# A two-layer decoder with linear attention, selective scan and cross attention

A Trainium2 kernel in Tile, and a series of changes to it. Each change is traced through the code, then its result is given.

The kernel carries four batches of 512 tokens through linear attention (`stage_A`), a selective scan (`stage_M`, `stage_G`), ternary feed-forward, attention over batches, cross attention (`stage_X`) and a table-weight feed-forward (`stage_F1`). TensorE multiplies float32r high and low parts with three products per pair, while VectorE, ScalarE and GpSimd do splits, activations and norms. Tiles come from tagged pools with fixed slot counts; `psm` holds four `mm` tiles and `psa` four accumulators, which together are the eight PSUM banks that the Trainium skill's page "PSUM — Partial Sum Buffer" gives a partition. `stage_A` and `stage_F1` are Python generators that the main code interleaves, and `fill` pops `unit_KV` closures that write keys, values and key norms to DRAM for `stage_X`. Tile derives the semaphores from tile accesses, so what the kernel must supply is a code order in which every tile is written before it is read and every slot can be freed.

## The inputs

The reference program's inputs, by name, type and shape:

~~~text
x: float32 [4, 512, 512]
ctx_1024: float32 [4, 512, 256]
L0_attn_q_w: float32 [512, 512]
L0_attn_q_b: float32 [512]
L0_attn_k_w: float32 [512, 512]
L0_attn_k_b: float32 [512]
L0_attn_v_w: float32 [512, 512]
L0_attn_v_b: float32 [512]
L0_attn_o_w: float32 [512, 512]
L0_attn_o_b: float32 [512]
L0_xattn_in_proj_w: float32 [512, 256]
L0_xattn_conv_w: float32 [512, 1, 4]
L0_xattn_conv_b: float32 [512]
L0_xattn_x_proj_w: float32 [48, 512]
L0_xattn_dt_proj_w: float32 [512, 16]
L0_xattn_dt_proj_b: float32 [512]
L0_xattn_A_log: float32 [512, 16]
L0_xattn_D: float32 [512]
L0_ffn_w_fc: float32 [1280, 512]
L0_ffn_w_proj: float32 [512, 1280]
L1_attn_weight_qkv: float32 [768, 512]
L1_attn_weight_proj: float32 [512, 512]
L1_xattn_Wq: float32 [512, 2048]
L1_xattn_Wk: float32 [256, 2048]
L1_xattn_Wv: float32 [256, 2048]
L1_xattn_Wo: float32 [2048, 512]
L1_xattn_gq: float32 [128]
L1_xattn_gk: float32 [128]
L1_ffn_lut: float32 [16]
L1_ffn_gate_idx: int32 [1376, 512]
L1_ffn_up_idx: int32 [1376, 512]
L1_ffn_down_idx: int32 [512, 1376]
~~~

## The kernel

This version passes the check below. Parts that the changes do not touch are left out, as marked.

~~~python
from collections import deque
from contextlib import ExitStack
import numpy as np
import concourse.bass as bass
import concourse.tile as tile
from concourse import mybir
from concourse.masks import make_identity
from concourse._compat import with_exitstack
F32 = mybir.dt.float32
F32R = mybir.dt.float32r
I32 = mybir.dt.int32
AF = mybir.ActivationFunctionType
ALU = mybir.AluOpType
AX = mybir.AxisListType
NB = 4
T = 512
D = 512
SP_QUADS = (
    (-2.321687378756357, 0.43240706918640565),
    (-1.4247363777333693, 2.702104908211726),
    (-0.0822521082478041, 3.2574703000495675),
    (1.0093577039499766, 1.1060629067889431),
)
SP_LEAD = 0.005232681294100975
FILL = dict(pre=(1, 1, 1, 1), mid=(2, 2, 1, 1), qkv=(1, 1, 0, 0), out=((1, 1), (1, 1), (0, 0), (0, 0)), rms=(1, 1, 0, 0))
F1_IN = (None, None, 0, 1)
LUT_AT = 2
MAGIC = 1597463040.0
SQ128 = 11.313708498984761
@with_exitstack
def decoder_kernel(ctx: ExitStack, tc: tile.TileContext, a: dict, out: bass.AP):
    nc = tc.nc
    V, S, G, PE, DM = nc.vector, nc.scalar, nc.gpsimd, nc.tensor, nc.sync
    def pool(name, bufs, **kw):
        return ctx.enter_context(tc.tile_pool(name=name, bufs=bufs, **kw))
    cpool = pool("c", 1)
    psa = pool("psa", 1, space=bass.MemoryType.PSUM)
    psm = pool("psm", 4, space=bass.MemoryType.PSUM)
    dram = pool("dr", 1, space=bass.MemoryType.DRAM)
    sb = pool("sb", 2)
    def mm_ps():
        return psm.tile([128, 512], F32, tag="mm", name="mmps")
    def tile2(tag, bufs, dt=F32, shape=(128, 512)):
        return sb.tile(list(shape), dt, tag=tag, name=tag, bufs=bufs)
    def tmp():
        return tile2("tmp", 5)
    ident = cpool.tile([128, 128], F32, name="ident")
    make_identity(nc, ident[:])
    ones32 = cpool.tile([128, 32], F32, name="ones32")
    V.memset(ones32[:], 1.0 / 128)
    onesN = cpool.tile([128, 128], F32, name="onesN")
    V.memset(onesN[:], 1.0)
    ones2 = cpool.tile([128, 128], F32R, name="ones2")
    V.tensor_copy(ones2[:], onesN[:])
    mask32 = cpool.tile([128, 128], F32, name="mask32")
    V.memset(mask32[:], 0.0)
    mask4 = cpool.tile([128, 4], F32, name="mask4")
    V.memset(mask4[:], 0.0)
    for j in range(4):
        V.memset(mask32[32 * j:32 * j + 32, 32 * j:32 * j + 32], 1.0)
        V.memset(mask4[32 * j:32 * j + 32, j:j + 1], 1.0)
    def cload(name, shape):
        t = cpool.tile(list(shape), F32, name="c_" + name)
        DM.dma_start(t[:], a[name])
        return t
    conv_w = cload("conv_w", (128, 4, 4))
    conv_b = cload("conv_b", (128, 4))
    dtb = cload("dt_b", (128, 4))
    Dp = cload("Dp", (128, 4))
    V.tensor_scalar(Dp[:], Dp[:], 0.5, None, ALU.mult)
    Aneg = cload("A_log", (128, 64))
    S.activation(Aneg[:], Aneg[:], AF.Exp)
    V.tensor_scalar(Aneg[:], Aneg[:], -1.0, None, ALU.mult)
    xpw = cload("x_projT", (128, 4, 128))
    bq = cload("q_b", (128, 4))
    xsc = cpool.tile([128, 1], F32, name="xsc")
    V.memset(xsc[:], 0.5)
    V.tensor_reduce(xsc[0:32, :], ident[0:32, 16:32], AX.X, ALU.add)
    V.tensor_scalar(xsc[0:32, :], xsc[0:32, :], -0.25, 0.5, ALU.mult, ALU.add)
    nbq = cpool.tile([128, 4], F32, name="nbq")
    V.tensor_scalar(nbq[:], bq[:], -1.0, None, ALU.mult)
    spc = cpool.tile([128, 4], F32, name="spc")
    for i, (qa, _) in enumerate(SP_QUADS):
        V.memset(spc[:, i:i + 1], qa)
    browt = cpool.tile([66, 512], F32R, name="browt")
    dtw = cload("dt_projT", (128, 128))
    brow = {}
    dA = []
    NDA = 2
    for i in range(NDA):
        t = cpool.tile([128, 2, 512], F32, name=f"dA{i}")
        G.memset(t[:, :, 0:1], 0.0)
        dA.append(t)
    dA_i = [0]
    gqk = cpool.tile([128, 1], F32, name="gqk")
    nguard = cpool.tile([128, 1], F32, name="nguard")
    lutb = cpool.tile([128, 16], F32, name="lutb")
    lutd = cpool.tile([128, 8], F32, name="lutd")
    def consts_brow():
        for bi, nm in enumerate(("k_b", "v_b", "o_b")):
            p0 = 32 * bi
            r0 = tmp()
            hi, lo = tile2("hh", 3, F32R), tile2("hl", 3, F32R)
            DM.dma_start(r0[0:1, :], a[nm])
            V.tensor_copy(hi[0:1, :], r0[0:1, :])
            V.tensor_tensor(lo[0:1, :], r0[0:1, :], hi[0:1, :], ALU.subtract)
            DM.dma_start(browt[p0:p0 + 1, :].bitcast(F32), hi[0:1, :].bitcast(F32))
            DM.dma_start(browt[p0 + 1:p0 + 2, :].bitcast(F32), lo[0:1, :].bitcast(F32))
            brow[nm] = (ones2[p0:p0 + 2, :], browt[p0:p0 + 2, :])
    def consts_late():
        gq = cload("gq", (128, 1))
        gk = cload("gk", (128, 1))
        V.tensor_tensor(gqk[:], gq[:], gk[:], ALU.mult)
        DM.dma_start(lutb[:], a["lut"].broadcast_to([128, 16]))
        lv = lutb[:].rearrange("p (j two) -> p j two", two=2)
# ... lines 116 to 124 left out
    def dscr(name, shape, dt=F32):
        return dram.tile(list(shape), dt, name="d_" + name, tag="d_" + name)
    NCH = dict(q_w=4, k_w=4, v_w=4, o_w=4, in_w=2, wq_a=4, wkv_a=2, wp_a=4,
# ... lines 128 to 134 left out
    wsc["ctx"] = [dscr(f"ctx{c}", (128, 2, 512)) for c in range(8)]
    x1_d = [[dscr(f"x1_{b}_{k}", (128, 512)) for k in range(4)] for b in range(NB)]
    xs_d = [[dscr(f"xs_{b}_{k}", (128, 512)) for k in range(4)] for b in range(NB)]
    xo_d = [[dscr(f"xo_{b}_{k}", (128, 512)) for k in range(4)] for b in range(NB)]
    bc_d = [dscr(f"bc{b}", (32, 512)) for b in range(NB)]
    K_d = [[dscr(f"K{b}_{h}", (128, 2, 512)) for h in range(16)] for b in range(NB)]
    V_d = [[[dscr(f"V{b}_{g}_{k}", (128, 4, 129)) for k in range(4)] for g in range(4)] for b in range(NB)]
    sk_d = [[dscr(f"sk{b}_{g}", (4, 512)) for g in range(4)] for b in range(NB)]
    sq_d = [[dscr(f"sq{b}_{g}", (4, 512)) for g in range(4)] for b in range(NB)]
    rq_d = [[dscr(f"rq{b}_{g}", (4, 512)) for g in range(4)] for b in range(NB)]
    kv_d = [[dscr(f"kv{b}_{k}", (128, 256)) for k in range(4)] for b in range(NB)]
    def split_raw(src, hi, lo, p=128):
        raw = tile2("xe", 2)
        DM.dma_start(raw[:p], src)
        S.copy(hi, raw[:p])
        G.tensor_tensor(lo, raw[:p], hi, ALU.subtract)
    have = set()
    def wload(name, c, p=128, w=512, keep=True):
        t = sb.tile([128, 2, w], F32R, tag="wst", name="wst", bufs=6)
        if (name, c) in have or name in ("gate", "up", "down", "gateL", "upL", "downL"):
            DM.dma_start(t[:p].bitcast(F32), wsc[name][c])
        else:
            split_raw(a[name][c], t[:p, 0, :], t[:p, 1, :], p)
            if keep:
                G.dma_start(wsc[name][c], t[:p].bitcast(F32))
                have.add((name, c))
        return t
    tern = {}
    def tern_stats(name):
        acc = cpool.tile([128, 10], F32, name="ta_" + name)
# ... lines 165 to 168 left out
        s1 = cpool.tile([128, 1], F32, name="ts_" + name)
# ... lines 170 to 172 left out
        m = cpool.tile([128, 3], F32, name="tm_" + name)
# ... lines 174 to 177 left out
    def tern_scale():
        s = cpool.tile([128, 1], F32, name="tsc")
        mf, mp = tern["fc"], tern["pj"]
        V.tensor_tensor(s[:], mf[:, 0:1], mf[:, 0:1], ALU.mult)
        V.tensor_tensor(s[:], s[:], mp[:, 0:1], ALU.mult)
        tern["all"] = s
    def tern_prep(name):
        m = tern[name]
        for c in range(10):
            for o in (0, 256):
                q = sb.tile([128, 256], F32, tag="l_leaf", name="l_leaf", bufs=4)
                lt = sb.tile([128, 256], F32, tag="l_bit", name="l_bit", bufs=4)
                raw = q[:]
                DM.dma_start(raw, a[name][c][:, o:o + 256])
                V.tensor_scalar(lt[:], raw, m[:, 2:3], None, ALU.is_lt)
                V.scalar_tensor_tensor(q[:], raw, m[:, 1:2], lt[:], ALU.is_gt, ALU.subtract)
                G.dma_start(wsc[name][c][:, o:o + 256], q[:])
    def tern_load(name, c):
        q = tile2("pt", 4, F32R)
        DM.dma_start(q[:].bitcast(F32), wsc[name][c])
        return q
    def prep_lut(name, c, p=128, w=512):
        hw = w // 2
        for o in (0, hw):
            bits = []
            for k in range(4):
                bits.append(sb.tile([128, 256], I32, tag="l_bit", name="l_bit", bufs=4))
# ... lines 205 to 209 left out
            for j in range(8):
                t = sb.tile([128, 256], F32, tag="l_leaf", name="l_leaf", bufs=4)
# ... lines 212 to 215 left out
                    G.tensor_scalar(t[:p, :hw], bits[0][:p, :hw], lutd[:p, j:j + 1],
                                    lutb[:p, 2 * j:2 * j + 1], ALU.mult, ALU.add)
                cur = (t, 0)
                while st and st[-1][1] == cur[1]:
                    lo_t, lev = st.pop()
                    V.copy_predicated(lo_t[:p, :hw], bits[lev + 1][:p, :hw], cur[0][:p, :hw])
                    cur = (lo_t, lev + 1)
                st.append(cur)
            w_t = st[0][0]
            hl = sb.tile([128, 2, 256], F32R, tag="l_hl", name="l_hl", bufs=1)
            S.copy(hl[:p, 0, :hw], w_t[:p, :hw])
            G.tensor_tensor(hl[:p, 1, :hw], w_t[:p, :hw], hl[:p, 0, :hw], ALU.subtract)
            G.dma_start(wsc[name][c][:, :, o:o + hw], hl[:p, :, :hw].bitcast(F32))
    def mm3(ps, lh, ll, rh, rl, start, stop):
        PE.matmul(ps, lh, rh, start=start, stop=False)
        PE.matmul(ps, lh, rl, start=False, stop=False)
        PE.matmul(ps, ll, rh, start=False, stop=stop)
    def rsqrt(src, w, eps, post=None):
        m = sb.tile([128, 16], F32, tag="rs_m", name="rs_m", bufs=3)
        hv = sb.tile([128, 16], F32, tag="rs_h", name="rs_h", bufs=3)
        y = sb.tile([128, 16], F32, tag="rs_y", name="rs_y", bufs=4)
        t = sb.tile([128, 16], F32, tag="rs_t", name="rs_t", bufs=3)
        it = sb.tile([128, 16], I32, tag="rs_i", name="rs_i", bufs=3)
        V.tensor_scalar(m[:, :w], src, eps, None, ALU.add)
        V.tensor_scalar(hv[:, :w], m[:, :w], -0.5, None, ALU.mult)
        V.tensor_scalar(it[:, :w], m[:, :w].bitcast(I32), 1, None, ALU.logical_shift_right)
        V.tensor_scalar(y[:, :w].bitcast(I32), it[:, :w], -1.0, MAGIC, ALU.mult, ALU.add)
        for i in range(3):
            V.tensor_tensor(t[:, :w], y[:, :w], y[:, :w], ALU.mult)
            V.tensor_tensor(t[:, :w], t[:, :w], hv[:, :w], ALU.mult)
            V.scalar_tensor_tensor(y[:, :w], t[:, :w], 1.5, y[:, :w], ALU.add, ALU.mult)
        if post is not None:
            V.tensor_scalar(y[:, :w], y[:, :w], post, None, ALU.mult)
        return y
    def ln_stats(mv, k, x):
        st = sb.tile([128, 6], F32, tag="bst", name="bst", bufs=4)
        V.bn_stats(st[:], x)
        V.bn_aggr(mv[:, k, :], st[:])
    def new_mv():
        return sb.tile([128, 4, 2], F32, tag="mv", name="mv", bufs=3)
    def ln_apply(x, mv, k, r, eng):
        if eng is V:
            V.tensor_scalar(x, x, mv[:, k, 0:1], r[:, k:k + 1], ALU.subtract, ALU.mult)
        else:
            nm = sb.tile([128, 1], F32, tag="nm", name="nm", bufs=4)
            V.scalar_tensor_tensor(nm[:], mv[:, k, 0:1], -1.0, r[:, k:k + 1], ALU.mult, ALU.mult)
            if eng is S:
                S.activation(x, x, AF.Identity, scale=r[:, k:k + 1], bias=nm[:])
            else:
                G.tensor_scalar(x, x, r[:, k:k + 1], nm[:], ALU.mult, ALU.add)
    def layernorm(xr, engs=(None, None, None, None)):
        mv = new_mv()
        for tb in range(4):
            ln_stats(mv, tb, xr[:, tb, :])
        r = rsqrt(mv[:, :, 1], 4, 1e-5)
        for tb in range(4):
            ln_apply(xr[:, tb, :], mv, tb, r, engs[tb] or V)
    def ln1(x):
        mv = new_mv()
        ln_stats(mv, 0, x)
        r = rsqrt(mv[:, 0:1, 1], 1, 1e-5)
        ln_apply(x, mv, 0, r, V)
    def new_xT():
        h = sb.tile([128, 4, 512], F32R, tag="xTh", name="xTh", bufs=1)
        l = sb.tile([128, 4, 512], F32R, tag="xTl", name="xTl", bufs=1)
        return h, l
    def transpose_split(src, h, l):
        ps = mm_ps()
        for fb in range(4):
            PE.transpose(ps[:, fb * 128:(fb + 1) * 128], src[:, fb * 128:(fb + 1) * 128], ident[:])
        pv = ps[:].rearrange("p (f t) -> p f t", f=4)
        S.copy(h, pv)
        V.tensor_tensor(l, pv, h, ALU.subtract)
    def to_xT(src):
        h, l = new_xT()
        for tb in range(4):
            ts = slice(tb * 128, tb * 128 + 128)
            transpose_split(src(tb), h[:, :, ts], l[:, :, ts])
        return h, l
    def accs():
        return [psa.tile([128, 512], F32, tag=f"acc{i}", name=f"acc{i}") for i in range(4)]
    fillers = deque()
    def fill(n=1):
        for _ in range(n):
            if fillers:
                fillers.popleft()()
    ow = []
    def load_ow():
        for kb in range(4):
            if kb < 2:
                t = tile2("kt", 2, F32R, (128, 2, 512))
                hi, lo = t[:, 0, :], t[:, 1, :]
            else:
                hi, lo = tile2("qh", 2, F32R)[:], tile2("ql", 2, F32R)[:]
            split_raw(a["o_w"][kb], hi, lo)
            ow.append((hi, lo))
    def stage_A(b):
        h, l = new_xT()
        for kb in range(4):
            raw = tmp()
            DM.dma_start(raw[:], a["xT"][b, kb])
            S.copy(h[:, kb, :], raw[:])
            G.tensor_tensor(l[:, kb, :], raw[:], h[:, kb, :], ALU.subtract)
        qp = []
        for ob in range(4):
            w = wload("q_w", ob)
            ps = mm_ps()
            for kb in range(4):
                ks = slice(kb * 128, kb * 128 + 128)
                mm3(ps[:], w[:, 0, ks], w[:, 1, ks], h[:, kb, :], l[:, kb, :], kb == 0, kb == 3)
            t, e = tile2("qg", 6), tmp()
            S.activation(e[:], ps[:], AF.Relu, scale=-1.0, bias=nbq[:, ob:ob + 1])
            S.activation(e[:], e[:], AF.Exp, scale=-1.0)
            S.activation(t[:], ps[:], AF.Relu, bias=bq[:, ob:ob + 1])
            G.tensor_tensor(t[:], t[:], e[:], ALU.add)
            qp.append(t)
            yield
        kw = [wload("k_w", kb) for kb in range(4)]
        kp = []
        for tb in range(4):
            ts = slice(tb * 128, tb * 128 + 128)
            ps = mm_ps()
            PE.matmul(ps[:], *brow["k_b"], start=True, stop=False)
            for kb in range(4):
                mm3(ps[:], h[:, kb, ts], l[:, kb, ts], kw[kb][:, 0, :], kw[kb][:, 1, :], False, kb == 3)
            t, e = tile2("pt", 4), tmp()
            S.activation(e[:], ps[:], AF.Relu, scale=-1.0)
            S.activation(e[:], e[:], AF.Exp, scale=-1.0)
            V.scalar_tensor_tensor(t[:], ps[:], 0.0, e[:], ALU.max, ALU.add)
            kp.append(t)
            yield
        vw = [wload("v_w", kb) for kb in range(4)]
        vv = []
        for tb in range(4):
            ts = slice(tb * 128, tb * 128 + 128)
            ps = mm_ps()
            PE.matmul(ps[:], *brow["v_b"], start=True, stop=False)
            for kb in range(4):
                mm3(ps[:], h[:, kb, ts], l[:, kb, ts], vw[kb][:, 0, :], vw[kb][:, 1, :], False, kb == 3)
            t = tile2("sq", 4, shape=(128, 4, 129))
            S.copy(t[:, :, 0:128], ps[:].rearrange("p (g e) -> p g e", g=4))
            G.memset(t[:, :, 128:129], 1.0)
            vv.append(t)
            yield
        kvt = tile2("vh", 2, shape=(128, 4, 132))
        kvm = [kvt[:, g, :] for g in range(4)]
        for g in range(4):
            ps = mm_ps()
            gs = slice(g * 128, g * 128 + 128)
            for tb in range(4):
                PE.matmul(ps[:, 0:129], kp[tb][:, gs], vv[tb][:, g, :], start=tb == 0, stop=tb == 3)
            t = kvm[g]
            V.tensor_tensor(t[:, 0:128], ps[:, 0:128], mask32[:], ALU.mult)
            V.tensor_scalar(t[:, 128:132], mask4[:], ps[:, 128:129], None, ALU.mult)
        yield
        prev = None
        for tb in range(5):
            nxt = None
            if tb < 4:
                ts = slice(tb * 128, tb * 128 + 128)
                at = tmp()
                for hf in range(2):
                    ps = mm_ps()
                    for g2 in range(2):
                        g = 2 * hf + g2
                        PE.matmul(ps[:, g2 * 132:g2 * 132 + 132], qp[g][:, ts], kvm[g], start=True, stop=True)
                    pv = ps[:, 0:264].rearrange("p (g e) -> p g e", g=2)
                    rz = sb.tile([128, 2, 4], F32, tag="A_rz", name="A_rz", bufs=4)
                    V.tensor_scalar(rz[:], pv[:, :, 128:132], 1e-6, None, ALU.add)
                    V.reciprocal(rz[:], rz[:])
                    V.tensor_tensor(
                        at[:, hf * 256:hf * 256 + 256].rearrange("p (g h d) -> p g h d", g=2, h=4),
                        pv[:, :, 0:128].rearrange("p g (h d) -> p g h d", h=4),
                        rz[:].unsqueeze(3).broadcast_to([128, 2, 4, 32]), ALU.mult)
                nxt = (tb, at)
            if prev is not None:
                ptb, pat = prev
                ah, al = tile2("hh", 3, F32R, (128, 4, 128)), tile2("hl", 3, F32R, (128, 4, 128))
                transpose_split(pat[:], ah[:], al[:])
                xt = tile2("on", 2)
                DM.dma_start(xt[:], a["x_tok"][b][:, ptb, :])
                ps = mm_ps()
                PE.matmul(ps[:], *brow["o_b"], start=True, stop=False)
                for kb in range(4):
                    mm3(ps[:], ah[:, kb, :], al[:, kb, :], ow[kb][0], ow[kb][1], False, kb == 3)
                V.tensor_tensor(xt[:], ps[:], xt[:], ALU.add)
                ln1(xt[:])
# ... lines 403 to 406 left out
    def units_MP(b):
        st = {}
        def start():
            st["u"] = sb.tile([128, 4, 512], F32, tag="M_u", name="M_u", bufs=1)
            st["dt"] = sb.tile([128, 4, 512], F32, tag="M_dt", name="M_dt", bufs=1)
            st["v"] = sb.tile([128, 4, 512], F32, tag="M_v", name="M_v", bufs=1)
            mst[b] = st
        def conv(d2):
            if d2 == 0:
                start()
            u = st["u"]
            ct = [wload("ctx", 2 * b + kb) for kb in range(2)]
            w = [wload("in_w", kb) for kb in range(2)]
            for db in (2 * d2, 2 * d2 + 1):
                dsl = slice(db * 128, db * 128 + 128)
                ps = mm_ps()
                for kb in range(2):
                    mm3(ps[:], w[kb][:, 0, dsl], w[kb][:, 1, dsl], ct[kb][:, 0, :], ct[kb][:, 1, :],
                        kb == 0, kb == 1)
                pad = tile2("rms", 1, shape=(128, 516))
                G.memset(pad[:, 0:3], 0.0)
                S.copy(pad[:, 3:515], ps[:])
                c = tmp()
                V.tensor_scalar(c[:], pad[:, 0:512], conv_w[:, db, 0:1], conv_b[:, db:db + 1], ALU.mult, ALU.add)
                for j in range(1, 4):
                    V.scalar_tensor_tensor(c[:], pad[:, j:j + 512], conv_w[:, db, j:j + 1], c[:], ALU.mult, ALU.add)
                th = tmp()
                S.activation(th[:], c[:], AF.Tanh, scale=0.5)
                V.scalar_tensor_tensor(u[:, db, :], th[:], 1.0, c[:], ALU.add, ALU.mult)
        def xproj():
            u = st["u"]
            ps = mm_ps()
            for db in range(4):
                PE.matmul(ps[:], xpw[:, db, :], u[:, db, :], start=db == 0, stop=db == 3)
            xd = tile2("M_xd", 1)
            S.activation(xd[:], ps[:], AF.Identity, scale=xsc[:])
            DM.dma_start(bc_d[b][0:16, :], xd[16:32, :])
            DM.dma_start(bc_d[b][16:32, :], xd[48:64, :])
            st["xd"] = xd
        def dtp(db):
            u, dt, v, xd = st["u"], st["dt"], st["v"], st["xd"]
            dsl = slice(db * 128, db * 128 + 128)
            ps = mm_ps()
            rs = slice(32 * db, 32 * db + 16)
            PE.matmul(ps[:], dtw[rs, :], xd[rs, :], start=True, stop=True)
            e, acc = tmp(), tmp()
            S.activation(e[:], ps[:], AF.Abs, bias=dtb[:, db:db + 1])
            S.activation(e[:], e[:], AF.Exp, scale=-1.0)
            V.tensor_scalar(dt[:, db, :], ps[:], dtb[:, db:db + 1], 0.0, ALU.add, ALU.max)
            for i, (_, qb) in enumerate(SP_QUADS):
                q = tmp()
                S.activation(q[:], e[:], AF.Square, bias=spc[:, i:i + 1])
                V.scalar_tensor_tensor(acc[:], q[:], qb, e[:] if i == 0 else acc[:], ALU.add, ALU.mult)
            V.scalar_tensor_tensor(dt[:, db, :], acc[:], SP_LEAD, dt[:, db, :], ALU.mult, ALU.add)
            G.tensor_tensor(v[:, db, :], u[:, db, :], dt[:, db, :], ALU.mult)
            G.tensor_scalar(u[:, db, :], u[:, db, :], Dp[:, db:db + 1], 0.0, ALU.mult, ALU.add)
        return [lambda: conv(0), lambda: conv(1), xproj] + [lambda db=db: dtp(db) for db in range(4)]
    def stage_M(b):
        y, dt, v = mst[b]["u"], mst[b]["dt"], mst[b]["v"]
        for n2 in range(8):
            Bt = sb.tile([128, 2, 512], F32, tag="M_BC", name="M_BC", bufs=3)
            Ct = sb.tile([128, 2, 512], F32, tag="M_BC", name="M_BC", bufs=3)
            DM.dma_start(Bt[:], bc_d[b][2 * n2:2 * n2 + 2, :].rearrange("(o n) t -> o n t", o=1).broadcast_to([128, 2, 512]))
            DM.dma_start(Ct[:], bc_d[b][16 + 2 * n2:18 + 2 * n2, :].rearrange("(o n) t -> o n t", o=1).broadcast_to([128, 2, 512]))
            for db in range(4):
                da = dA[dA_i[0] % NDA]
                dA_i[0] += 1
                for j in range(2):
                    n = 2 * n2 + j
                    S.activation(da[:, j, 1:512], dt[:, db, 1:512], AF.Exp, scale=Aneg[:, db * 16 + n:db * 16 + n + 1])
                s = sb.tile([128, 2, 512], F32, tag="M_s", name="M_s", bufs=2)
                V.tensor_tensor(s[:], v[:, db:db + 1, :].broadcast_to([128, 2, 512]), Bt[:], ALU.mult)
                sf = s[:].rearrange("p n t -> p (n t)")
                V.tensor_tensor_scan(sf, da[:].rearrange("p n t -> p (n t)"), sf, 0.0, ALU.mult, ALU.add)
                V.tensor_tensor(s[:], s[:], Ct[:], ALU.mult)
                G.tensor_tensor(y[:, db, :], s[:, 0, :], y[:, db, :], ALU.add)
                G.tensor_tensor(y[:, db, :], s[:, 1, :], y[:, db, :], ALU.add)
    def stage_G(b):
        y = mst[b]["u"]
        xr = sb.tile([128, 4, 512], F32, tag="xr", name="xr", bufs=1)
        for k in range(4):
            DM.dma_start(xr[:, k, :], x1_d[b][k])
        for db in range(4):
            sg = tmp()
            S.activation(sg[:], xr[:, db, :], AF.Tanh, scale=0.5)
            V.scalar_tensor_tensor(sg[:], sg[:], 1.0, xr[:, db, :], ALU.add, ALU.mult)
            V.scalar_tensor_tensor(y[:, db, :], sg[:], 0.5, y[:, db, :], ALU.mult, ALU.mult)
        for lb in range(4):
            ps = mm_ps()
            for db in range(4):
                PE.transpose(ps[:, db * 128:db * 128 + 128], y[:, db, lb * 128:lb * 128 + 128], ident[:])
            V.tensor_tensor(xr[:, lb, :], ps[:], xr[:, lb, :], ALU.add)
        layernorm(xr, (V, S, V, G))
        return xr
# ... lines 501 to 534 left out
    def stage_L1A_qkv(b, xr):
# ... lines 536 to 539 left out
        for tb in range(4):
# ... lines 541 to 553 left out
            S.copy(own[:, tb % 2, :], psk[:, 0:256])
            if b < NB - 1:
                S.dma_start(kv_d[b][tb], own[:, tb % 2, :])
            qs.append((q, own[:, tb % 2, :]))
        return qs
    def load_kv(b, tb):
        kvs = []
        for j in range(b):
            if (tb * b + j) % 2 == 0:
                kvl[0] = tile2("qg", 6, shape=(128, 2, 256))
            t = kvl[0][:, (tb * b + j) % 2, :]
            DM.dma_start(t, kv_d[j][tb])
            kvs.append(t)
        return kvs
    kvl = [None]
    def stage_L1A_att(b, tbs, qs):
        n, m = b + 1, len(tbs)
        kvs = [load_kv(b, tb) + [qs[tb][1]] for tb in tbs]
        sc = sb.tile([128, 2, 4, 16], F32, tag="L_sc", name="L_sc", bufs=2)
# ... lines 573 to 579 left out
        mx = sb.tile([128, 2, 16], F32, tag="L_mx", name="L_mx", bufs=2)
        sm = sb.tile([128, 2, 16], F32, tag="L_sm", name="L_sm", bufs=2)
        def over_j(dst, op):
            if n == 1:
                V.tensor_copy(dst[:, :m, :], sc[:, :m, 0, :])
            else:
                V.tensor_tensor(dst[:, :m, :], sc[:, :m, 0, :], sc[:, :m, 1, :], op)
                for j in range(2, n):
                    V.tensor_tensor(dst[:, :m, :], dst[:, :m, :], sc[:, :m, j, :], op)
# ... lines 589 to 607 left out
    def stage_L1A_out(b, tbs, os_, xr):
        ohl = []
        for o in os_:
            oh, ol = tile2("hh", 3, F32R, (128, 4, 128)), tile2("hl", 3, F32R, (128, 4, 128))
            transpose_split(o[:], oh[:], ol[:])
            ohl.append((oh, ol))
        wp = [wload("wp_a", kb) for kb in range(4)]
        for tb, (oh, ol) in zip(tbs, ohl):
            ps = mm_ps()
            for kb in range(4):
                mm3(ps[:], oh[:, kb, :], ol[:, kb, :], wp[kb][:, 0, :], wp[kb][:, 1, :], kb == 0, kb == 3)
            V.tensor_tensor(xr[:, tb, :], ps[:], xr[:, tb, :], ALU.add)
    def rms_rows(sqs, dst):
        ps = mm_ps()
        for j in range(4):
            PE.matmul(ps[32 * j:32 * j + 32, :], ones32[:], sqs[j][:], start=True, stop=True)
        t = tile2("rms", 1)
        S.copy(t[:], ps[:])
        S.dma_start(dst, t[0:128:32, :])
    def unit_KV(b, g):
# ... lines 628 to 630 left out
        for hd in range(4):
# ... lines 632 to 637 left out
            sqs.append(sq)
            kt = tile2("kt", 2, F32R, (128, 2, 512))
            S.copy(kt[:, 0, :], ps[:])
            V.tensor_tensor(kt[:, 1, :], ps[:], kt[:, 0, :], ALU.subtract)
            DM.dma_start(K_d[b][4 * g + hd], kt[:].bitcast(F32))
        wv = [wload("Wv", 2 * g + kb) for kb in range(2)]
        for kvb in range(4):
# ... lines 645 to 652 left out
            if kvb == 0:
                rms_rows(sqs, sk_d[b][g])
    def units_KV(b):
        return [lambda g=g: unit_KV(b, g) for g in range(4)]
    LOOK = 6
    def stage_X(b, xr, hook=None):
# ... lines 659 to 663 left out
        def proj(i):
# ... lines 665 to 676 left out
            if hd == 3:
                rms_rows([sqs[4 * g + j] for j in range(4)], sq_d[b][g])
                cq = sb.tile([128, 16], F32, tag="cq", name="cq", bufs=2)
# ... lines 680 to 682 left out
                ck = sb.tile([128, 16], F32, tag="ck", name="ck", bufs=2)
                DM.dma_start(ck[:], sk_d[b][g][:].rearrange("h (k p) -> p (h k)", p=128))
                rk = sb.tile([128, 16], F32, tag="rk", name="rk", bufs=3)
                V.tensor_copy(rk[:], rsqrt(ck[:], 16, 1e-5, post=1.0 / SQ128)[:])
                rks[g] = rk
        def norm(i):
            g, hd = i // 4, i % 4
            rb = tile2("rb", 2)
            DM.dma_start(rb[:], rq_d[b][g][hd:hd + 1, :].broadcast_to([128, 512]))
            t = qg.pop(i)
            V.tensor_tensor(t[:], t[:], rb[:], ALU.mult)
            qh, ql = tile2("qh", 2, F32R), tile2("ql", 2, F32R)
            S.copy(qh[:], t[:])
            G.tensor_tensor(ql[:], t[:], qh[:], ALU.subtract)
            qn[i] = (qh, ql)
        def score(i):
            g, hd = i // 4, i % 4
            kt = tile2("kt", 2, F32R, (128, 2, 512))
            DM.dma_start(kt[:].bitcast(F32), K_d[b][i])
            qh, ql = qn.pop(i)
            pt = []
            for kvb in range(4):
                ks = slice(kvb * 128, kvb * 128 + 128)
                ps = mm_ps()
                mm3(ps[:], kt[:, 0, ks], kt[:, 1, ks], qh[:], ql[:], True, True)
                p = tile2("pt", 4)
                S.activation(p[:], ps[:], AF.Exp, scale=rks[g][:, 4 * hd + kvb:4 * hd + kvb + 1], bias=nguard[:])
                pt.append(p)
            return pt
        def pv(i, pt):
# ... lines 713 to 717 left out
            for q2 in range(2):
# ... lines 719 to 725 left out
                rz = sb.tile([128, 2, 1], F32, tag="X_rz", name="X_rz", bufs=4)
# ... lines 727 to 730 left out
        def trn(on):
            oh, ol = tile2("hh", 3, F32R, (128, 4, 128)), tile2("hl", 3, F32R, (128, 4, 128))
            transpose_split(on[:], oh[:], ol[:])
            return oh, ol
        def wo(i, o2):
            oh, ol = o2
            w = wload("Wo", i)
            for tb in range(4):
                mm3(acc[tb][:], oh[:, tb, :], ol[:, tb, :], w[:, 0, :], w[:, 1, :], i == 0, i == 15)
        for i in range(4):
            proj(i)
        fill(FILL["rms"][b])
        for i in range(4, LOOK):
            proj(i)
        norm(0)
        on = None
        for i in range(16):
            pt = score(i)
            o2 = trn(on) if i else None
            if i + LOOK < 16:
                proj(i + LOOK)
            if i + 1 < 16:
                norm(i + 1)
            if hook is not None and i == 11:
                hook()
            if i:
                wo(i - 1, o2)
            on = pv(i, pt)
        wo(15, trn(on))
        return acc
    def stage_X_end(b, acc):
        for tb in range(4):
            t = tile2("xe", 2)
            DM.dma_start(t[:], xs_d[b][tb])
            V.tensor_tensor(t[:], acc[tb][:], t[:], ALU.add)
            ln1(t[:])
            DM.dma_start(xo_d[b][tb], t[:])
    def stage_F1(b):
        def get(tb):
            t = tile2("xe", 2)
            DM.dma_start(t[:], xo_d[b][tb])
            return t[:]
        h, l = to_xT(get)
        yield
        acc = accs()
        prev = None
        for c in range(12):
            nxt = None
            if c < 11:
                last = c == 10
                m = 96 if last else 128
                sfx, cc = ("L", 0) if last else ("", c)
                pss = []
                for nm in ("gate", "up"):
                    w = wload(nm + sfx, cc, w=4 * m)
                    ps = mm_ps()
                    for kb in range(4):
                        ks = slice(kb * m, kb * m + m)
                        mm3(ps[:m, :], w[:, 0, ks], w[:, 1, ks], h[:, kb, :], l[:, kb, :], kb == 0, kb == 3)
                    pss.append(ps)
                s = tmp()
                S.activation(s[:m, :], pss[0][:m, :], AF.Tanh, scale=0.5)
                V.scalar_tensor_tensor(s[:m, :], s[:m, :], 1.0, pss[0][:m, :], ALU.add, ALU.mult)
                V.tensor_tensor(s[:m, :], s[:m, :], pss[1][:m, :], ALU.mult)
                hh, hl = tile2("hh", 3, F32R), tile2("hl", 3, F32R)
                S.copy(hh[:m, :], s[:m, :])
                V.tensor_tensor(hl[:m, :], s[:m, :], hh[:m, :], ALU.subtract)
                nxt = (hh, hl, wload("down" + sfx, cc, p=m), m)
            if prev is not None:
                hh, hl, wd, m = prev
                for tb in range(4):
                    ts = slice(tb * 128, tb * 128 + 128)
                    mm3(acc[tb][:], hh[:m, ts], hl[:m, ts], wd[:m, 0, :], wd[:m, 1, :], c == 1, c == 11)
            prev = nxt
            yield
        if b == NB - 1:
            xr = sb.tile([128, 4, 512], F32, tag="xr", name="xr", bufs=1)
            for tb in range(4):
                DM.dma_start(xr[:, tb, :], xo_d[b][tb])
            for tb in range(4):
                V.scalar_tensor_tensor(xr[:, tb, :], acc[tb][:], 0.5, xr[:, tb, :], ALU.mult, ALU.add)
            layernorm(xr, (V, S, G, V))
            ts_ = [xr[:, tb, :] for tb in range(4)]
        for tb in range(4):
            if b < NB - 1:
                t = tile2("xe", 2)
                DM.dma_start(t[:], xo_d[b][tb])
                V.scalar_tensor_tensor(t[:], acc[tb][:], 0.5, t[:], ALU.mult, ALU.add)
                ln1(t[:])
                src = t[:]
            else:
                src = ts_[tb]
            DM.dma_start(out[b * 512 + tb * 128:b * 512 + tb * 128 + 128, :], src)
    mp = deque(units_MP(0))
    consts_brow()
    gens = stage_A(0)
    for i in range(13):
        next(gens)
        if mp and i >= 1:
            mp.popleft()()
    load_ow()
    consts_late()
    tern_stats("fc")
    tern_stats("pj")
    tern_scale()
    tern_prep("fc")
    tern_prep("pj")
    for b in range(1, NB):
        nxt = stage_A(b)
        for i in range(5):
            next(gens, None)
            next(nxt)
        next(gens, None)
        for i in range(8):
            next(nxt)
        gens = nxt
    for _ in gens:
        pass
    stage_M(0)
    luts = [(nm, c, 128, 512) for c in range(10) for nm in ("gate", "up", "down")]
    luts += [("gateL", 0, 128, 384), ("upL", 0, 128, 384), ("downL", 0, 96, 512)]
    for b in range(NB):
        fillers.extend(units_KV(b))
    xr = stage_G(0)
    for b in range(NB):
        fill(FILL["pre"][b])
        stage_F0(xr, deque(units_MP(b + 1)) if b + 1 < NB else deque())
        fill(FILL["mid"][b])
        qs = stage_L1A_qkv(b, xr)
        f1 = stage_F1(F1_IN[b]) if F1_IN[b] is not None else iter(())
        fill(FILL["qkv"][b])
        if b == LUT_AT:
            for x in luts:
                prep_lut(*x)
        for _ in range(3):
            next(f1, None)
        for k, tbs in enumerate(((0, 1), (2, 3))):
            os_ = stage_L1A_att(b, tbs, qs)
            for _ in range(4):
                next(f1, None)
            stage_L1A_out(b, tbs, os_, xr)
            fill(FILL["out"][b][k])
        layernorm(xr, (V, S, V, G))
        for _ in f1:
            pass
        last = stage_F1(NB - 2) if b == NB - 1 else None
        acc = stage_X(b, xr, None if last is None else lambda: next(last))
        if b + 1 < NB:
            stage_M(b + 1)
            xr = stage_G(b + 1)
        stage_X_end(b, acc)
    f1 = stage_F1(NB - 1)
    for _ in range(11):
        next(last)
    next(f1)
    for _ in last:
        pass
    for _ in f1:
        pass
def _kmajor(wT):
    return wT.reshape(-1, 128, wT.shape[1])
def _layout(i):
    def oblk(wT, nblk):
        return wT.reshape(4, 128, nblk, 128).transpose(2, 1, 0, 3).reshape(nblk, 128, 512)
    def col4(v):
        return v.reshape(4, 128).T
    d = {}
    x = i["x"]
    d["x_tok"] = x.reshape(4, 4, 128, 512).transpose(0, 2, 1, 3)
    d["xT"] = x.transpose(0, 2, 1).reshape(4, 4, 128, 512)
    d["ctx"] = i["ctx_1024"].transpose(0, 2, 1).reshape(8, 128, 512)
    d["q_w"] = oblk(i["L0_attn_q_w"].T, 4)
    for k in "kvo":
        d[k + "_w"] = _kmajor(i[f"L0_attn_{k}_w"].T)
        d[k + "_b"] = i[f"L0_attn_{k}_b"].reshape(1, 512)
    d["q_b"] = col4(i["L0_attn_q_b"])
    d["in_w"] = _kmajor(i["L0_xattn_in_proj_w"].T)
    d["conv_w"] = i["L0_xattn_conv_w"].reshape(4, 128, 4).transpose(1, 0, 2)
    d["conv_b"] = col4(i["L0_xattn_conv_b"])
    xp, dt_ = i["L0_xattn_x_proj_w"], range(16)
    d["x_projT"] = xp[[*dt_, *range(16, 32), *dt_, *range(32, 48), *dt_, *range(32, 48), *dt_, *range(32, 48)]].T.reshape(4, 128, 128).transpose(1, 0, 2)
    d["dt_projT"] = np.zeros((4, 32, 128), np.float32)
    d["dt_projT"][:, 0:16, :] = i["L0_xattn_dt_proj_w"].reshape(4, 128, 16).transpose(0, 2, 1)
    d["dt_projT"] = d["dt_projT"].reshape(128, 128)
    d["dt_b"] = col4(i["L0_xattn_dt_proj_b"])
    d["A_log"] = i["L0_xattn_A_log"].reshape(4, 128, 16).transpose(1, 0, 2).reshape(128, 64)
    d["Dp"] = col4(i["L0_xattn_D"])
    d["fc"] = oblk(i["L0_ffn_w_fc"].T, 10)
    d["pj"] = _kmajor(i["L0_ffn_w_proj"].T)
    wqkv = i["L1_attn_weight_qkv"].reshape(4, 6, 32, 512)
    d["wq_a"] = _kmajor(wqkv[:, 0:4].reshape(512, 512).T)
    kv = np.concatenate([wqkv[:, 4].reshape(128, 512), wqkv[:, 5].reshape(128, 512)], 0).T
    d["wkv_a"] = kv.reshape(2, 2, 128, 256).transpose(0, 2, 1, 3).reshape(2, 128, 512)
    d["wp_a"] = _kmajor(i["L1_attn_weight_proj"].T)
    def grp(w):
        kb = w.shape[0] // 128
        return w.reshape(kb, 128, 4, 512).transpose(2, 0, 1, 3).reshape(4 * kb, 128, 512)
    d["Wq"] = oblk(i["L1_xattn_Wq"], 16)
    d["Wk"] = grp(i["L1_xattn_Wk"])
    d["Wv"] = grp(i["L1_xattn_Wv"])
    d["Wo"] = _kmajor(i["L1_xattn_Wo"])
    d["gq"] = i["L1_xattn_gq"].reshape(128, 1)
    d["gk"] = i["L1_xattn_gk"].reshape(128, 1)
    d["gq_row"] = i["L1_xattn_gq"].reshape(1, 128)
    d["gk_row"] = i["L1_xattn_gk"].reshape(1, 128)
    d["lut"] = i["L1_ffn_lut"].reshape(1, 16)
    for nm in ("gate", "up"):
        w = i[f"L1_ffn_{nm}_idx"].T
        d[nm] = oblk(w[:, :1280], 10)
        d[nm + "L"] = w[:, 1280:].reshape(4, 128, 96).transpose(1, 0, 2).reshape(1, 128, 384)
    w = i["L1_ffn_down_idx"].T
    d["down"] = w[:1280].reshape(10, 128, 512)
    d["downL"] = w[1280:].reshape(1, 96, 512)
    return d
def kernel(**inputs):
# ... lines 946 to 951 left out
    args = {k[3:]: nc.dram_tensor(k, v.shape, mybir.dt.from_np(v.dtype), kind="ExternalInput").ap()
            for k, v in arrays.items()}
    o = nc.dram_tensor("out_0", (2048, 512), F32, kind="ExternalOutput").ap()
# ... lines 955 to 959 left out
~~~

## The check

Each version is built for the chip and then run in the instruction-level simulator with its race detector on. The run must end, and the outputs must be finite and agree with the reference within bounds. A version can fail by a data race (a PSUM bank conflict among them), a semaphore race, a deadlock, NaN or inf, wrong values, a read of memory that it has not written, or a refusal by the build. The simulator fills memory that was never written with NaN and refuses most reads of bytes that still belong to an earlier tile. Tile gives a tile its slot at its first write; tiles of one tag take their slots in the order in which the code first writes them, while other ready work may be reordered; a deadlock over slots is found when the kernel is built.

## Change 1, to the kernel above

~~~diff
--- before.py
+++ after.py
@@ -22,7 +22,7 @@
     (1.0093577039499766, 1.1060629067889431),
 )
 SP_LEAD = 0.005232681294100975
-FILL = dict(pre=(1, 1, 1, 1), mid=(2, 2, 1, 1), qkv=(1, 1, 0, 0), out=((1, 1), (1, 1), (0, 0), (0, 0)), rms=(1, 1, 0, 0))
+FILL = dict(A=((1,), (1,), (1,)), pre=(1, 1, 1, 0), mid=(1, 1, 1, 1), qkv=(1, 1, 0, 0), out=((1, 1), (1, 0), (0, 0), (0, 0)), rms=(1, 1, 1, 0))
 F1_IN = (None, None, 0, 1)
 LUT_AT = 2
 MAGIC = 1597463040.0
@@ -303,8 +303,9 @@
     def load_ow():
         for kb in range(4):
             if kb < 2:
-                t = tile2("kt", 2, F32R, (128, 2, 512))
-                hi, lo = t[:, 0, :], t[:, 1, :]
+                if kb == 0:
+                    t = sb.tile([128, 4, 512], F32R, tag="xr", name="ow", bufs=1)
+                hi, lo = t[:, 2 * kb, :], t[:, 2 * kb + 1, :]
             else:
                 hi, lo = tile2("qh", 2, F32R)[:], tile2("ql", 2, F32R)[:]
             split_raw(a["o_w"][kb], hi, lo)
@@ -821,6 +822,8 @@
             else:
                 src = ts_[tb]
             DM.dma_start(out[b * 512 + tb * 128:b * 512 + tb * 128 + 128, :], src)
+    for b in range(NB):
+        fillers.extend(units_KV(b))
     mp = deque(units_MP(0))
     consts_brow()
     gens = stage_A(0)
@@ -843,14 +846,14 @@
         next(gens, None)
         for i in range(8):
             next(nxt)
+            if i in FILL["A"][b - 1]:
+                fill(1)
         gens = nxt
     for _ in gens:
         pass
     stage_M(0)
     luts = [(nm, c, 128, 512) for c in range(10) for nm in ("gate", "up", "down")]
     luts += [("gateL", 0, 128, 384), ("upL", 0, 128, 384), ("downL", 0, 96, 512)]
-    for b in range(NB):
-        fillers.extend(units_KV(b))
     xr = stage_G(0)
     for b in range(NB):
         fill(FILL["pre"][b])
~~~

The change puts the first two `o_w` blocks in one `xr` tile, queues `units_KV` early, and runs one unit at `i == 1` of each later `stage_A`, with other `FILL` counts rearranged. Two things are to be checked: whether the `wst` tiles of `unit_KV` can get slots beside the `kw` tiles at that point, and whether the `ow` tile's last read precedes `stage_G`'s first write of `xr`.

Five `next(nxt)` calls cover the four q blocks and `tb == 0` of the k loop; `i == 0` runs `tb == 1` and `i == 1` runs `tb == 2`. When `fill(1)` runs, `kw` still holds 4 of 6 `wst` slots for `tb == 3`, which comes later in the code. A unit multiplies its batch's context by `Wk`. In `conv` a batch's context takes two `wst` tiles, and `_layout` cuts `Wk` by the same `grp` as `Wv`, two blocks a group. Finishing one head needs four live tiles; two slots are left.

So none of the unit's four head `ps` tiles can be finished and freed. The `ps` of `tb == 3` follows them in the tag `mm`, which has four slots, and gets no turn. The unit waits for `kw`'s slots, `kw` waits for `tb == 3`, and `tb == 3` waits for the unit: a deadlock.

The `ow` tile's last reader precedes `stage_G(0)` in the code, because `for _ in gens:` drains `stage_A(3)` first. Those readers stand behind the same blocked `mm` tag, so `xr` is never released either.

Verdict: it deadlocks.

Result: the version deadlocked.

~~~text
DeadlockException: Deadlock detected!
Tile xe_1932 (needed by I-1933, InstDMACopy from kernel.py::148) is waiting for a slot of tag 'xe' (without tag= or offset=, a tile's tag is its name) of pool 'sb' (bufs=2); all of that tag's slots are held by xe_1868, xe_1874.
Tile xr_4033 (needed by I-4034, InstDMACopy from kernel.py::489) is waiting for a slot of tag 'xr' (without tag= or offset=, a tile's tag is its name) of pool 'sb' (bufs=1); all of that tag's slots are held by ow_1079.
Tile wst_1867 (needed by I-1870, InstTensorCopy from kernel.py::149) is waiting for a slot of tag 'wst' (without tag= or offset=, a tile's tag is its name) of pool 'sb' (bufs=6); all of that tag's slots are held by wst_1798, wst_1800, wst_1802, wst_1804, wst_1863, wst_1865.
[cut]
~~~

## Change 2, to the kernel above

~~~diff
--- before.py
+++ after.py
@@ -22,7 +22,7 @@
     (1.0093577039499766, 1.1060629067889431),
 )
 SP_LEAD = 0.005232681294100975
-FILL = dict(pre=(1, 1, 1, 1), mid=(2, 2, 1, 1), qkv=(1, 1, 0, 0), out=((1, 1), (1, 1), (0, 0), (0, 0)), rms=(1, 1, 0, 0))
+FILL = dict(A=((2,), (2,), (2,)), pre=(1, 1, 1, 0), mid=(1, 1, 1, 1), qkv=(1, 1, 0, 0), out=((1, 1), (1, 0), (0, 0), (0, 0)), rms=(1, 1, 1, 0))
 F1_IN = (None, None, 0, 1)
 LUT_AT = 2
 MAGIC = 1597463040.0
@@ -303,8 +303,9 @@
     def load_ow():
         for kb in range(4):
             if kb < 2:
-                t = tile2("kt", 2, F32R, (128, 2, 512))
-                hi, lo = t[:, 0, :], t[:, 1, :]
+                if kb == 0:
+                    t = sb.tile([128, 4, 512], F32R, tag="xr", name="ow", bufs=1)
+                hi, lo = t[:, 2 * kb, :], t[:, 2 * kb + 1, :]
             else:
                 hi, lo = tile2("qh", 2, F32R)[:], tile2("ql", 2, F32R)[:]
             split_raw(a["o_w"][kb], hi, lo)
@@ -843,14 +844,14 @@
         next(gens, None)
         for i in range(8):
             next(nxt)
+            if i in FILL["A"][b - 1]:
+                fill(1)
         gens = nxt
     for _ in gens:
         pass
     stage_M(0)
     luts = [(nm, c, 128, 512) for c in range(10) for nm in ("gate", "up", "down")]
     luts += [("gateL", 0, 128, 384), ("upL", 0, 128, 384), ("downL", 0, 96, 512)]
-    for b in range(NB):
-        fillers.extend(units_KV(b))
     xr = stage_G(0)
     for b in range(NB):
         fill(FILL["pre"][b])
~~~

The change puts the first two `o_w` blocks in one `xr` tile, adds `fill` calls at `i == 2` of `stage_A`, rearranges `FILL`, and deletes the `fillers.extend` loop before `stage_G(0)`. Two things are to be checked: whether the `ow` tile is released before `stage_G` first writes `xr`, and whether `K_d`, `V_d` and `sk_d` are written for each batch before `stage_X` reads them.

The `ow` tile takes the one slot of `xr`, and `t[:, 2 * kb, :]` with `t[:, 2 * kb + 1, :]` uses its four rows for `kb` 0 and 1. Its last readers are the output products of `stage_A(3)`, which `for _ in gens:` drains before `stage_M(0)` and `stage_G(0)`. No reader comes after the first `DM.dma_start(xr[:, k, :], x1_d[b][k])`, so the slot is free in time.

`K_d`, `V_d` and `sk_d` belong to `unit_KV`, whose closures come from `units_KV(b)`. The deleted loop held `fillers.extend(units_KV(b))`, and the diff adds no other call of it. `fillers = deque()` stays empty. `fill` tests `if fillers:`, so every call, the new ones at `i == 2` included, does nothing, whatever the counts in `FILL`.

Of 16 units 0 run. `stage_X(0)` calls `proj(0)` to `proj(3)`; at `hd == 3` the line `DM.dma_start(ck[:], sk_d[b][g][:].rearrange("h (k p) -> p (h k)", p=128))` reads `sk_d[0][0]`, 4 rows of 512 that nothing wrote. In the code this precedes `score(0)` and its read of `K_d[0][0]`, so NaN enters through `sk_d`.

Verdict: it produces NaN or inf.

Result: the version produced NaN or inf.

~~~text
NonfiniteError: d_sk0_0_448 has 2048 nan elements, 100%
~~~

## Change 3, to the kernel above

~~~diff
--- before.py
+++ after.py
@@ -22,7 +22,7 @@
     (1.0093577039499766, 1.1060629067889431),
 )
 SP_LEAD = 0.005232681294100975
-FILL = dict(pre=(1, 1, 1, 1), mid=(2, 2, 1, 1), qkv=(1, 1, 0, 0), out=((1, 1), (1, 1), (0, 0), (0, 0)), rms=(1, 1, 0, 0))
+FILL = dict(A=((2,), (2,), (2,)), pre=(1, 1, 1, 0), mid=(1, 1, 1, 1), qkv=(1, 1, 0, 0), out=((1, 1), (1, 0), (0, 0), (0, 0)), rms=(1, 1, 1, 0))
 F1_IN = (None, None, 0, 1)
 LUT_AT = 2
 MAGIC = 1597463040.0
@@ -303,8 +303,9 @@
     def load_ow():
         for kb in range(4):
             if kb < 2:
-                t = tile2("kt", 2, F32R, (128, 2, 512))
-                hi, lo = t[:, 0, :], t[:, 1, :]
+                if kb == 0:
+                    t = sb.tile([128, 4, 512], F32R, tag="xr", name="ow", bufs=1)
+                hi, lo = t[:, 2 * kb, :], t[:, 2 * kb + 1, :]
             else:
                 hi, lo = tile2("qh", 2, F32R)[:], tile2("ql", 2, F32R)[:]
             split_raw(a["o_w"][kb], hi, lo)
@@ -821,6 +822,8 @@
             else:
                 src = ts_[tb]
             DM.dma_start(out[b * 512 + tb * 128:b * 512 + tb * 128 + 128, :], src)
+    for b in range(NB):
+        fillers.extend(units_KV(b))
     mp = deque(units_MP(0))
     consts_brow()
     gens = stage_A(0)
@@ -843,14 +846,14 @@
         next(gens, None)
         for i in range(8):
             next(nxt)
+            if i in FILL["A"][b - 1]:
+                fill(1)
         gens = nxt
     for _ in gens:
         pass
     stage_M(0)
     luts = [(nm, c, 128, 512) for c in range(10) for nm in ("gate", "up", "down")]
     luts += [("gateL", 0, 128, 384), ("upL", 0, 128, 384), ("downL", 0, 96, 512)]
-    for b in range(NB):
-        fillers.extend(units_KV(b))
     xr = stage_G(0)
     for b in range(NB):
         fill(FILL["pre"][b])
~~~

The change puts the first two `o_w` blocks in one `xr` tile, queues `units_KV` before `stage_A`, and runs one unit at `i == 2` of each later `stage_A`, with other `FILL` counts rearranged. Two things are to be checked: whether `unit_KV` can get its `wst`, `kt` and `sq` slots at that point, and whether the `ow` tile's last read precedes `stage_G`'s first write of `xr`.

At `i == 2` the step just run is `tb == 3` of the k loop, the last reader of `kw`; `vw` is loaded at `i == 3`. Every `wst` tile written earlier has its readers ahead of `fill(1)`, so all six slots come free without later code. `load_ow` no longer takes `kt`, and each of its two slots is freed by `DM.dma_start(K_d[b][4 * g + hd], kt[:].bitcast(F32))`. The four `sq` slots last held the previous batch's `vv`, read before that batch's 13th `yield`; the next `vv` follows `rms_rows(sqs, sk_d[b][g])`, which reads the unit's four. The unit gets its slots of these three tags.

The `ow` tile fills the one `xr` slot with rows 0 to 3. Its last readers are in `stage_A(3)`, which `for _ in gens:` drains before `stage_G(0)` issues `DM.dma_start(xr[:, k, :], x1_d[b][k])`. The slot is released by then.

Three units run in the `stage_A` loop. With the `FILL` counts, 8, 13, 16 and 16 stand before the four `stage_X` calls, which need 4, 8, 12 and 16.

Verdict: it passes the check.

Result: the version passed the check.
